# A change to a kernel

A Trainium2 kernel in raw Bass. Each change is traced through the code before it is run; then its result is given, and at the end why.

## The inputs

The reference program's inputs, by name, type and shape:

~~~text
dense_ctx: float32 [2048, 16]
ids: int32 [2048, 32]
tbl_0: float32 [1000, 64]
tbl_1: float32 [1000, 64]
tbl_2: float32 [1000, 64]
tbl_3: float32 [1250, 64]
tbl_4: float32 [1250, 64]
tbl_5: float32 [1250, 64]
tbl_6: float32 [1250, 64]
tbl_7: float32 [1000, 64]
tbl_8: float32 [12500, 64]
tbl_9: float32 [125000, 64]
tbl_10: float32 [1250, 64]
tbl_11: float32 [1250, 64]
tbl_12: float32 [1000, 64]
tbl_13: float32 [1000, 64]
tbl_14: float32 [12500, 64]
tbl_15: float32 [125000, 64]
tbl_16: float32 [1250, 64]
tbl_17: float32 [125000, 64]
tbl_18: float32 [1250, 64]
tbl_19: float32 [12500, 64]
tbl_20: float32 [1250, 64]
tbl_21: float32 [12500, 64]
tbl_22: float32 [12500, 64]
tbl_23: float32 [1250, 64]
tbl_24: float32 [1000, 64]
tbl_25: float32 [1250, 64]
tbl_26: float32 [1000, 64]
tbl_27: float32 [1250, 64]
tbl_28: float32 [1250, 64]
tbl_29: float32 [12500, 64]
tbl_30: float32 [1250, 64]
tbl_31: float32 [1250, 64]
W_top1: float32 [512, 512]
b_top1: float32 [512]
W_top2: float32 [512, 256]
b_top2: float32 [256]
W_top3: float32 [256, 1]
L0_rec_kernel: float32 [64, 496, 64]
~~~

## The kernel

This version passes the check below.

~~~python
import numpy as np
import concourse.bass as bass
import concourse.mybir as mybir
from contextlib import ExitStack
F32 = mybir.dt.float32
F32R = mybir.dt.float32r
I32 = mybir.dt.int32
ALU = mybir.AluOpType
ACT = mybir.ActivationFunctionType
P = 128
B, FIELDS, D = 2048, 32, 64
DENSE = 16
H1, H2 = 512, 256
CHUNK = 512
CHUNKS = B // CHUNK
TILES = CHUNK // P
IDS_HALF = FIELDS // 2
GROUPS = [(j, k) for j in range(1, FIELDS) for k in range((j + 1) // 2)]
NG = len(GROUPS)
PAIRS = NG // 2
QUADS = NG // 4
BLOCKS = 2 * NG // P
QUADS_PER_BLOCK = QUADS // BLOCKS
FIRST = {j: GROUPS.index((j, 0)) for j in range(1, FIELDS)}
LAST = {j: FIRST[j] + (j + 1) // 2 - 1 for j in range(1, FIELDS)}
K_BLOCK = 1024
K_BLOCKS = NG * P // K_BLOCK
LANDING = 8
PRODUCT_SLOTS = 4
def transpose_before_pair(f):
    return 0 if f <= 2 else FIRST[f - 1] // 2 + 1
def z_row(q):
    return P * (q // 64) + 32 * (q % 4) + 2 * (q % 64 // 4)
def build(nc, ids, dense_t, tables, kern, w1, b1, w2, b2, w3, out):
    z_dram = nc.dram_tensor("z_scratch", [CHUNKS, BLOCKS, P, CHUNK], F32, kind="Internal").ap()
    ctx = ExitStack()
    with ctx:
        def sem(name):
            return ctx.enter_context(nc.semaphore(name))
        def sb(name, shape, dt=F32, on=ctx):
            return on.enter_context(nc.sbuf_tensor(name, shape, dt))
        selector = sb("selector", [P, 62])
        identity = sb("identity", [P, P])
        b1_sb = sb("b1_sb", [P, H1 // P])
        b2_sb = sb("b2_sb", [P, H2 // P])
        w3_sb = sb("w3_sb", [P, H2 // P])
        ids_sb = [sb(f"ids_sb{h}", [P, TILES, IDS_HALF], I32) for h in range(2)]
        pair_phase = ExitStack()
        k_split = sb("k_split", [P, NG * P], F32R, pair_phase)
        xt = sb("xt", [P, FIELDS // 2, CHUNK], F32, pair_phase)
        x_hi = sb("x_hi", [P, 2, CHUNK], F32R, pair_phase)
        x_lo = sb("x_lo", [P, 2, CHUNK], F32R, pair_phase)
        landing = sb("landing", [P, LANDING, TILES, D], F32, pair_phase)
        product = sb("product", [P, PRODUCT_SLOTS, 2, CHUNK], F32, pair_phase)
        k_raw = product[:, 0:2].rearrange("p a b n -> p a (b n)")
        doubled = sb("doubled", [P, 2, TILES, 2, D], F32, pair_phase)
        z_stage = sb("z_stage", [P, CHUNK], F32, pair_phase)
        pair_phase.close()
        mlp_phase = ExitStack()
        w1_sb = sb("w1_sb", [P, H1 // P, H1], F32, mlp_phase)
        w2_sb = sb("w2_sb", [P, H1 // P, H2], F32, mlp_phase)
        z_sb = sb("z_sb", [P, CHUNKS, BLOCKS, CHUNK], F32, mlp_phase)
        h1_sb = sb("h1_sb", [P, 2, H1 // P, CHUNK], F32, mlp_phase)
        h2_sb = sb("h2_sb", [P, CHUNKS, H2 // P, CHUNK], F32, mlp_phase)
        y_sb = sb("y_sb", [P, CHUNK], F32, mlp_phase)
        mlp_phase.close()
        mlp_bytes = 4 * (4 * H1 + 4 * H2 + CHUNKS * BLOCKS * CHUNK + 2 * 4 * CHUNK + CHUNKS * 2 * CHUNK + CHUNK)
        mlp_free_pair = -(-mlp_bytes // (4 * P)) // 2 + 1
        t_ps = ctx.enter_context(nc.psum_tensor("t_ps", [P, 2, 2, CHUNK], F32))
        x_ps = ctx.enter_context(nc.psum_tensor("x_ps", [P, 2, CHUNK], F32))
        z_ps = ctx.enter_context(nc.psum_tensor("z_ps", [P, 2, CHUNK], F32))
        ids_loaded = [sem(f"ids_loaded{h}") for h in range(2)]
        gathered = [sem(f"gathered{s}") for s in range(LANDING)]
        doubles_made = sem("doubles_made")
        transposed = sem("transposed")
        lo_made = sem("lo_made")
        xt_copied = sem("xt_copied")
        t_done = sem("t_done")
        products_done = sem("products_done")
        summed = sem("summed")
        z_copied = sem("z_copied")
        z_stored = sem("z_stored")
        k_loaded = [sem(f"k_loaded{s}") for s in range(2)]
        k_rounded = sem("k_rounded")
        k_split_done = sem("k_split_done")
        fields_started = sem("fields_started")
        identity_zeroed = sem("identity_zeroed")
        selector_zeroed = sem("selector_zeroed")
        constants = sem("constants")
        small_loaded = sem("small_loaded")
        w_loaded = sem("w_loaded")
        z_loaded = [sem(f"z_loaded{c}") for c in range(CHUNKS)]
        dense_loaded = [sem(f"dense_loaded{c}") for c in range(CHUNKS)]
        l1_done = sem("l1_done")
        h1_made = sem("h1_made")
        l2_done = sem("l2_done")
        h2_made = sem("h2_made")
        l3_done = sem("l3_done")
        y_made = sem("y_made")
        y_stored = sem("y_stored")
        block = ctx.enter_context(nc.Block())
        @block.sync
        def _(sp):
            def load_ids(c, h):
                rows = ids[bass.ds(c * CHUNK, CHUNK), h * IDS_HALF:(h + 1) * IDS_HALF]
                sp.dma_start(ids_sb[h][:], rows.rearrange("(t p) f -> p t f", p=P)).then_inc(ids_loaded[h], 16)
            load_ids(0, 0)
            load_ids(0, 1)
            for n in range(K_BLOCKS):
                if n >= 2:
                    sp.wait_ge(k_split_done, n - 1)
                for half in range(2):
                    sp.dma_start(k_raw[half * D:(half + 1) * D, n % 2, :],
                                 kern[:, n * K_BLOCK:(n + 1) * K_BLOCK]).then_inc(k_loaded[n % 2], 16)
            sp.dma_start(b1_sb[:], b1.rearrange("(p m) -> p m", p=P)).then_inc(small_loaded, 16)
            sp.dma_start(b2_sb[:], b2.rearrange("(p m) -> p m", p=P)).then_inc(small_loaded, 16)
            sp.dma_start(w3_sb[:], w3.rearrange("(p m) -> p m", p=P)).then_inc(small_loaded, 16)
            def chunk(c, more):
                for b in range(BLOCKS):
                    sp.wait_ge(z_copied, (c + 1) * BLOCKS + b + 1)
                    sp.dma_start(z_dram[bass.ds(c, 1), b].rearrange("a p n -> (a p) n"), z_stage[:])\
                      .then_inc(z_stored, 16)
                    if more and b == 0:
                        sp.wait_ge(transposed, (c + 1) * FIELDS + IDS_HALF)
                        load_ids(c + 1, 0)
                if more:
                    sp.wait_ge(transposed, (c + 2) * FIELDS)
                    load_ids(c + 1, 1)
            with sp.Fori(0, CHUNKS - 1) as c:
                chunk(c, True)
            chunk(CHUNKS - 1, False)
            sp.wait_ge(y_made, CHUNKS)
            sp.dma_start(out.rearrange("(c n) o -> c (n o)", c=CHUNKS), y_sb[0:97:32, :]).then_inc(y_stored, 16)
            sp.wait_ge(y_stored, 16)
        @block.gpsimd
        def _(pool):
            pool.memset(identity[:], 0.0).then_inc(identity_zeroed, 1)
            pool.wait_ge(identity_zeroed, 1)
            pool.affine_select(out=identity[:], in_=identity[:], compare_op=ALU.not_equal, fill=1.0, base=0,
                               pattern=[[-1, P]], channel_multiplier=1).then_inc(constants, 1)
            with pool.Fori(0, CHUNKS) as c:
                for f in range(FIELDS):
                    h, col = f // IDS_HALF, f % IDS_HALF
                    if col == 0:
                        pool.wait_ge(ids_loaded[h], (c + 1) * 16)
                    pool.wait_ge(doubles_made, (c + 1) * FIELDS + f - LANDING + 1)
                    pool.sem_inc(fields_started, 1)
                    for t in range(TILES):
                        pool.indirect_dma_start(
                            out=landing[:, f % LANDING, t, :], out_offset=None, in_=tables[f][:, :],
                            in_offset=bass.IndirectOffsetOnAxis(ap=ids_sb[h][:, t, col:col + 1], axis=0),
                        ).then_inc(gathered[f % LANDING], 16)
            pool.wait_ge(t_done, CHUNKS * PAIRS + mlp_free_pair)
            pool.dma_start(w1_sb[:], w1.rearrange("(k p) n -> p k n", p=P)).then_inc(w_loaded, 16)
            pool.dma_start(w2_sb[:], w2.rearrange("(k p) n -> p k n", p=P)).then_inc(w_loaded, 16)
            def load_z(c):
                pool.wait_ge(z_stored, 16 * BLOCKS * (c + 1))
                pool.dma_start(z_sb[:, c], z_dram[c].rearrange("b p n -> p b n")).then_inc(z_loaded[c], 16)
            def load_dense(c):
                pool.wait_ge(z_loaded[c], 16)
                for m in range(DENSE):
                    row = z_row(LAST[2 * m + 1]) + 1
                    pool.dma_start(z_sb[row % P:row % P + 1, c, row // P, :],
                                 dense_t[m:m + 1, c * CHUNK:(c + 1) * CHUNK]).then_inc(dense_loaded[c], 16)
            for c in range(CHUNKS - 1):
                load_z(c)
            for c in range(CHUNKS - 1):
                load_dense(c)
            load_z(CHUNKS - 1)
            load_dense(CHUNKS - 1)
        @block.tensor
        def _(pe):
            pe.sem_inc(transposed, FIELDS)
            pe.sem_inc(t_done, PAIRS)
            pe.sem_inc(summed, QUADS)
            pe.wait_ge(constants, 3)
            def transpose_field(c, f):
                pe.wait_ge(doubles_made, (c + 1) * FIELDS + f + 1)
                pe.wait_ge(xt_copied, (c + 1) * FIELDS + f - 1)
                pe.wait_ge(lo_made, (c + 1) * (FIELDS - 1) + (f - 2 if f >= 2 else f - 1))
                for t in range(TILES):
                    last = pe.transpose(x_ps[:, f % 2, t * P:(t + 1) * P],
                                        doubled[:, f % 2, t].rearrange("p a d -> p (a d)"), identity[:])
                last.then_inc(transposed, 1)
            def contract_pair(c, p):
                pe.wait_ge(products_done, (c + 1) * PAIRS + p - 1)
                for g in range(2):
                    q = 2 * p + g
                    j, k = GROUPS[q]
                    if k == 0:
                        pe.wait_ge(lo_made, (c + 1) * (FIELDS - 1) + j)
                    if q % (K_BLOCK // P) == 0:
                        pe.wait_ge(k_split_done, q // (K_BLOCK // P) + 1)
                    w = k_split[:, q * P:(q + 1) * P]
                    pe.matmul(t_ps[:, p % 2, g, :], w, x_hi[:, j % 2, :], start=True, stop=False)
                    last = pe.matmul(t_ps[:, p % 2, g, :], w, x_lo[:, j % 2, :], start=False, stop=True)
                last.then_inc(t_done, 1)
            def sum_quad(c, Q):
                b, r = Q // QUADS_PER_BLOCK, Q % QUADS_PER_BLOCK
                if r == 0:
                    pe.wait_ge(z_copied, (c + 1) * BLOCKS + b - 1)
                pe.wait_ge(products_done, (c + 1) * PAIRS + 2 * Q + 2)
                for s in range(4):
                    last = pe.matmul(z_ps[32 * s:32 * s + 32, b % 2, :], selector[:, 30 - 2 * r:62 - 2 * r],
                                     product[:, (2 * Q + s // 2) % PRODUCT_SLOTS, s % 2, :],
                                     start=(r == 0), stop=(r == QUADS_PER_BLOCK - 1), skip_group_check=True)
                last.then_inc(summed, 1)
            with pe.Fori(0, CHUNKS) as c:
                for p in range(PAIRS):
                    for f in range(FIELDS):
                        if transpose_before_pair(f) == p:
                            transpose_field(c, f)
                    contract_pair(c, p)
                    if p % 2 and p > 1:
                        sum_quad(c, p // 2 - 1)
                sum_quad(c, QUADS - 1)
            pe.wait_ge(w_loaded, 32)
            pe.wait_ge(small_loaded, 48)
            def layer1(c):
                pe.wait_ge(z_loaded[c], 16)
                pe.wait_ge(dense_loaded[c], 16 * DENSE)
                for m in range(H1 // P):
                    if c:
                        pe.wait_ge(h1_made, (c - 1) * 4 + m + 1)
                    for k in range(BLOCKS):
                        last = pe.matmul(t_ps[:, m // 2, m % 2, :], w1_sb[:, k, m * P:(m + 1) * P],
                                         z_sb[:, c, k, :], start=(k == 0), stop=(k == BLOCKS - 1))
                    last.then_inc(l1_done, 1)
            def layer2(c):
                pe.wait_ge(h1_made, (c + 1) * 4)
                for m in range(H2 // P):
                    if c:
                        pe.wait_ge(h2_made, (c - 1) * 2 + m + 1)
                    for k in range(H1 // P):
                        last = pe.matmul(x_ps[:, m, :], w2_sb[:, k, m * P:(m + 1) * P],
                                         h1_sb[:, c % 2, k, :], start=(k == 0), stop=(k == H1 // P - 1))
                    last.then_inc(l2_done, 1)
            layer1(0)
            for c in range(CHUNKS):
                if c + 1 < CHUNKS:
                    layer1(c + 1)
                layer2(c)
            pe.wait_ge(h2_made, CHUNKS * 2)
            pe.wait_ge(z_copied, (CHUNKS + 1) * BLOCKS)
            for k in range(H2 // P):
                for c in range(CHUNKS):
                    last = pe.matmul(z_ps[32 * c:32 * c + 1, 0, :], w3_sb[:, k:k + 1], h2_sb[:, c, k, :],
                                     start=(k == 0), stop=(k == H2 // P - 1), skip_group_check=True)
            last.then_inc(l3_done, 1)
        @block.scalar
        def _(act):
            act.sem_inc(doubles_made, FIELDS)
            act.sem_inc(xt_copied, FIELDS)
            act.sem_inc(z_copied, BLOCKS)
            for n in range(K_BLOCKS):
                act.wait_ge(k_loaded[n % 2], 32 * (n // 2 + 1))
                act.activation(k_split[:, n * K_BLOCK:(n + 1) * K_BLOCK], k_raw[:, n % 2, :], ACT.Copy)\
                   .then_inc(k_rounded, 1)
            def double_field(c, f):
                act.wait_ge(gathered[f % LANDING], (c * (FIELDS // LANDING) + f // LANDING + 1) * 16 * TILES)
                act.wait_ge(transposed, (c + 1) * FIELDS + f - 1)
                rows = landing[:, f % LANDING].rearrange("p t (a d) -> p t a d", a=1).to_broadcast((P, TILES, 2, D))
                act.activation(doubled[:, f % 2], rows, ACT.Copy).then_inc(doubles_made, 1)
            def take_field(c, f):
                half = slice(D * (f % 2), D * (f % 2) + D)
                act.wait_ge(transposed, (c + 1) * FIELDS + f + 1)
                if f:
                    if f >= 3:
                        act.wait_ge(t_done, (c + 1) * PAIRS + LAST[f - 2] // 2 + 1)
                    else:
                        act.wait_ge(t_done, c * PAIRS + LAST[f + FIELDS - 2 if f == 1 else FIELDS - 2] // 2 + 1)
                    act.activation(x_hi[:, f % 2, :], x_ps[:, f % 2, :], ACT.Copy)
                act.wait_ge(products_done, c * PAIRS + (FIRST[FIELDS - 1] + f // 2) // 2 + 1)
                act.activation(xt[half, f // 2, :], x_ps[half, f % 2, :], ACT.Copy).then_inc(xt_copied, 1)
            def take_block(c, b):
                act.wait_ge(summed, (c + 1) * QUADS + (b + 1) * QUADS_PER_BLOCK)
                if b:
                    act.wait_ge(z_stored, (c * BLOCKS + b) * 16)
                else:
                    act.wait_ge(z_stored, c * BLOCKS * 16)
                act.activation(z_stage[:], z_ps[:, b % 2, :], ACT.Copy).then_inc(z_copied, 1)
            with act.Fori(0, CHUNKS) as c:
                double_field(c, 0)
                double_field(c, 1)
                for p in range(PAIRS):
                    for f in range(FIELDS):
                        if transpose_before_pair(f) == p:
                            take_field(c, f)
                            if f + 2 < FIELDS:
                                double_field(c, f + 2)
                    if p % (2 * QUADS_PER_BLOCK) == 1 and p > 1:
                        take_block(c, p // (2 * QUADS_PER_BLOCK) - 1)
                take_block(c, BLOCKS - 1)
            act.wait_ge(small_loaded, 48)
            def hidden1(c):
                for m in range(H1 // P):
                    act.wait_ge(l1_done, c * 4 + m + 1)
                    if c >= 2 and m == 0:
                        act.wait_ge(l2_done, (c - 1) * 2)
                    act.activation(h1_sb[:, c % 2, m, :], t_ps[:, m // 2, m % 2, :], ACT.Relu,
                                   bias=b1_sb[:, m:m + 1]).then_inc(h1_made, 1)
            def hidden2(c):
                for m in range(H2 // P):
                    act.wait_ge(l2_done, c * 2 + m + 1)
                    act.activation(h2_sb[:, c, m, :], x_ps[:, m, :], ACT.Relu,
                                   bias=b2_sb[:, m:m + 1]).then_inc(h2_made, 1)
            hidden1(0)
            for c in range(CHUNKS):
                if c + 1 < CHUNKS:
                    hidden1(c + 1)
                hidden2(c)
        @block.vector
        def _(dve):
            dve.memset(selector[:], 0.0).then_inc(selector_zeroed, 1)
            dve.wait_ge(selector_zeroed, 1)
            dve.memset(selector[0:D, 30:31], 1.0).then_inc(constants, 1)
            dve.memset(selector[D:P, 31:32], 1.0).then_inc(constants, 1)
            dve.sem_inc(lo_made, FIELDS - 1)
            dve.sem_inc(products_done, PAIRS)
            for n in range(K_BLOCKS):
                dve.wait_ge(k_rounded, n + 1)
                cols = slice(n * K_BLOCK, (n + 1) * K_BLOCK)
                dve.tensor_tensor(k_split[D:P, cols], k_raw[D:P, n % 2, :], k_split[D:P, cols].bitcast(F32),
                                  op=ALU.subtract).then_inc(k_split_done, 1)
            def take_field(c, f):
                dve.wait_ge(xt_copied, (c + 1) * FIELDS + f + 1)
                dve.tensor_tensor(x_lo[:, f % 2, :], x_ps[:, f % 2, :], x_hi[:, f % 2, :].bitcast(F32),
                                  op=ALU.subtract).then_inc(lo_made, 1)
            def multiply_pair(c, p):
                q = 2 * p
                (j, k), (j2, k2) = GROUPS[q], GROUPS[q + 1]
                if k == 0 or k2 == 0:
                    dve.wait_ge(xt_copied, (c + 1) * FIELDS + (j2 if k2 == 0 else j) + 1)
                dve.wait_ge(t_done, (c + 1) * PAIRS + p + 1)
                dve.wait_ge(summed, (c + 1) * QUADS + p // 2 - 1)
                slot = p % PRODUCT_SLOTS
                if j == j2:
                    last = dve.tensor_tensor(product[:, slot], t_ps[:, p % 2], xt[:, k:k + 2, :], op=ALU.mult)
                else:
                    dve.tensor_tensor(product[:, slot, 0], t_ps[:, p % 2, 0], xt[:, k, :], op=ALU.mult)
                    last = dve.tensor_tensor(product[:, slot, 1], t_ps[:, p % 2, 1], xt[:, k2, :], op=ALU.mult)
                last.then_inc(products_done, 1)
            with dve.Fori(0, CHUNKS) as c:
                for p in range(PAIRS):
                    for f in range(1, FIELDS):
                        if transpose_before_pair(f) == p:
                            take_field(c, f)
                    multiply_pair(c, p)
            dve.wait_ge(l3_done, 1)
            for c in range(CHUNKS):
                dve.tensor_copy(y_sb[32 * c:32 * c + 1, :], z_ps[32 * c:32 * c + 1, 0, :]).then_inc(y_made, 1)
def pair_index(i, j):
    return i * (FIELDS - 1) - i * (i - 1) // 2 + (j - i - 1)
def kernel(**inputs):
    import concourse.bacc as bacc
    from concourse.bass_utils import run_bass_kernel_spmd
    k_in = np.asarray(inputs["L0_rec_kernel"])
    kern = np.zeros((D, NG, 2, D), k_in.dtype)
    w1_in = np.asarray(inputs["W_top1"])
    w1 = np.zeros_like(w1_in)
    for q, (j, k) in enumerate(GROUPS):
        for h in range(2):
            row = z_row(q) + h
            if 2 * k + h < j:
                n = pair_index(2 * k + h, j)
                kern[:, q, h] = k_in[:, n]
                w1[row] = w1_in[n]
            else:
                w1[row] = w1_in[FIELDS * (FIELDS - 1) // 2 + k]
    arrays = {
        "ids": np.ascontiguousarray(inputs["ids"]),
        "dense_t": np.ascontiguousarray(np.asarray(inputs["dense_ctx"]).T),
        "kern": kern.reshape(D, NG * P),
        "w1": w1,
        "b1": np.ascontiguousarray(np.asarray(inputs["b_top1"]).reshape(-1, P).T).reshape(-1),
        "w2": np.ascontiguousarray(inputs["W_top2"]),
        "b2": np.ascontiguousarray(np.asarray(inputs["b_top2"]).reshape(-1, P).T).reshape(-1),
        "w3": np.ascontiguousarray(np.asarray(inputs["W_top3"]).reshape(-1, P).T).reshape(-1),
    }
    for f in range(FIELDS):
        arrays[f"tbl_{f}"] = np.ascontiguousarray(inputs[f"tbl_{f}"])
    nc = bacc.Bacc("TRN2", target_bir_lowering=False, num_devices=1)
    ap = {n: nc.dram_tensor(n, a.shape, mybir.dt.from_np(a.dtype), kind="ExternalInput").ap()
          for n, a in arrays.items()}
    out = nc.dram_tensor("y", (B, 1), F32, kind="ExternalOutput").ap()
    build(nc, ap["ids"], ap["dense_t"], [ap[f"tbl_{f}"] for f in range(FIELDS)], ap["kern"],
          ap["w1"], ap["b1"], ap["w2"], ap["b2"], ap["w3"], out)
    r = run_bass_kernel_spmd(nc, [arrays], core_ids=[0])
    return r.results[0]["y"]
~~~

## The check

Each version is built for the chip and then run in the instruction-level simulator with its race detector on. The run must end, and the outputs must be finite and agree with the reference within bounds. A version can fail by a data race, a semaphore race, a deadlock, NaN or inf, wrong values, a read of memory that it has not written, or a refusal by the build. The simulator fills memory that was never written with NaN and refuses most reads of bytes that still belong to an earlier tile.

## Change 1, to the kernel above

~~~diff
--- before.py
+++ after.py
@@ -15,22 +15,67 @@
 CHUNKS = B // CHUNK
 TILES = CHUNK // P
 IDS_HALF = FIELDS // 2
-GROUPS = [(j, k) for j in range(1, FIELDS) for k in range((j + 1) // 2)]
+PREFETCHED = 8
+def groups_in_order():
+    steps = {j: [(j, k) for k in range((j + 1) // 2)] for j in range(1, FIELDS)}
+    low = PREFETCHED // 2
+    order = [g for j in range(1, FIELDS - 2) for g in steps[j]]
+    order += [g for k in range(low) for g in ((FIELDS - 2, k), (FIELDS - 1, k))]
+    return order + steps[FIELDS - 2][low:] + steps[FIELDS - 1][low:]
+GROUPS = groups_in_order()
 NG = len(GROUPS)
-PAIRS = NG // 2
 QUADS = NG // 4
+EARLY = sum((j + 1) // 2 for j in range(1, PREFETCHED)) // 4
+LATE = QUADS - EARLY
 BLOCKS = 2 * NG // P
 QUADS_PER_BLOCK = QUADS // BLOCKS
-FIRST = {j: GROUPS.index((j, 0)) for j in range(1, FIELDS)}
-LAST = {j: FIRST[j] + (j + 1) // 2 - 1 for j in range(1, FIELDS)}
-K_BLOCK = 1024
-K_BLOCKS = NG * P // K_BLOCK
-LANDING = 8
+LATE_QUADS = [(0, q) for q in range(EARLY, QUADS)]
+BODY = LATE_QUADS[:-2] + [(1, 0)] + LATE_QUADS[-2:] + [(1, q) for q in range(1, EARLY)]
+LAST_BODY = LATE_QUADS
+NEXT_FIELDS = {LATE - 7: 0, LATE - 6: 1, LATE - 1: 2, LATE: 3, LATE + 1: 4}
+PREPARED = len(NEXT_FIELDS)
+def first_unit(j):
+    return (GROUPS.index((j, 0)) // 4) - EARLY
+def last_unit(j):
+    return (GROUPS.index((j, (j - 1) // 2)) // 4) - EARLY
+FIELD_UNIT = {m: max(first_unit(2 * m) - 3, last_unit(2 * m - 3) + 1 if m > PREPARED else 0)
+              for m in range(PREPARED, FIELDS // 2)}
+K_COLS = 4 * P
+K_AHEAD = 16
+LANDING = 4
 PRODUCT_SLOTS = 4
-def transpose_before_pair(f):
-    return 0 if f <= 2 else FIRST[f - 1] // 2 + 1
+LO_BEHIND = 1
+X_SLOTS = 4
+def x_slot(f):
+    return f - 1 if f < 4 else f % X_SLOTS
+def x_slot_before(f):
+    order = [g for g in range(f - 1, 0, -1)] + [g for g in range(FIELDS - 1, f - 1, -1)]
+    return next((g, g >= f) for g in order if x_slot(g) == x_slot(f))
 def z_row(q):
     return P * (q // 64) + 32 * (q % 4) + 2 * (q % 64 // 4)
+def quads_before(c, q):
+    if q >= EARLY:
+        body = LAST_BODY if isinstance(c, int) and c == CHUNKS - 1 else BODY
+        return c * QUADS + EARLY + body.index((0, q))
+    if isinstance(c, int) and c == 0:
+        return q
+    return (c - 1) * QUADS + EARLY + BODY.index((1, q))
+def items_before(c, q, item=0):
+    return 2 * quads_before(c, q) + item
+def ring_slot(c, q, item, slots):
+    return items_before(c if isinstance(c, int) else 1, q, item) % slots
+def items_through(c, j, k):
+    g = GROUPS.index((j, k))
+    return items_before(c, g // 4, g % 4 // 2) + 1
+def wait(engine, semaphore, value):
+    if not isinstance(value, int) or value > 0:
+        engine.wait_ge(semaphore, value)
+def run_chunks(engine, first, body, last):
+    first()
+    body(0)
+    with engine.Fori(1, CHUNKS - 1) as c:
+        body(c)
+    last(CHUNKS - 1)
 def build(nc, ids, dense_t, tables, kern, w1, b1, w2, b2, w3, out):
     z_dram = nc.dram_tensor("z_scratch", [CHUNKS, BLOCKS, P, CHUNK], F32, kind="Internal").ap()
     ctx = ExitStack()
@@ -48,12 +93,11 @@
         pair_phase = ExitStack()
         k_split = sb("k_split", [P, NG * P], F32R, pair_phase)
         xt = sb("xt", [P, FIELDS // 2, CHUNK], F32, pair_phase)
-        x_hi = sb("x_hi", [P, 2, CHUNK], F32R, pair_phase)
-        x_lo = sb("x_lo", [P, 2, CHUNK], F32R, pair_phase)
-        landing = sb("landing", [P, LANDING, TILES, D], F32, pair_phase)
+        x_hi = sb("x_hi", [P, X_SLOTS, CHUNK], F32R, pair_phase)
+        x_lo = sb("x_lo", [P, X_SLOTS, CHUNK], F32R, pair_phase)
+        landing = sb("landing", [P, LANDING, TILES, 2, D], F32, pair_phase)
         product = sb("product", [P, PRODUCT_SLOTS, 2, CHUNK], F32, pair_phase)
-        k_raw = product[:, 0:2].rearrange("p a b n -> p a (b n)")
-        doubled = sb("doubled", [P, 2, TILES, 2, D], F32, pair_phase)
+        k_raw = sb("k_raw", [P, 2, K_COLS], F32, pair_phase)
         z_stage = sb("z_stage", [P, CHUNK], F32, pair_phase)
         pair_phase.close()
         mlp_phase = ExitStack()
@@ -65,16 +109,18 @@
         y_sb = sb("y_sb", [P, CHUNK], F32, mlp_phase)
         mlp_phase.close()
         mlp_bytes = 4 * (4 * H1 + 4 * H2 + CHUNKS * BLOCKS * CHUNK + 2 * 4 * CHUNK + CHUNKS * 2 * CHUNK + CHUNK)
-        mlp_free_pair = -(-mlp_bytes // (4 * P)) // 2 + 1
+        mlp_quads = -(-mlp_bytes // (4 * K_COLS))
         t_ps = ctx.enter_context(nc.psum_tensor("t_ps", [P, 2, 2, CHUNK], F32))
         x_ps = ctx.enter_context(nc.psum_tensor("x_ps", [P, 2, CHUNK], F32))
         z_ps = ctx.enter_context(nc.psum_tensor("z_ps", [P, 2, CHUNK], F32))
         ids_loaded = [sem(f"ids_loaded{h}") for h in range(2)]
         gathered = [sem(f"gathered{s}") for s in range(LANDING)]
-        doubles_made = sem("doubles_made")
+        fields_started = sem("fields_started")
         transposed = sem("transposed")
+        xt_copied = sem("xt_copied")
+        hi_made = sem("hi_made")
         lo_made = sem("lo_made")
-        xt_copied = sem("xt_copied")
+        x_ready = sem("x_ready")
         t_done = sem("t_done")
         products_done = sem("products_done")
         summed = sem("summed")
@@ -83,7 +129,6 @@
         k_loaded = [sem(f"k_loaded{s}") for s in range(2)]
         k_rounded = sem("k_rounded")
         k_split_done = sem("k_split_done")
-        fields_started = sem("fields_started")
         identity_zeroed = sem("identity_zeroed")
         selector_zeroed = sem("selector_zeroed")
         constants = sem("constants")
@@ -104,31 +149,40 @@
             def load_ids(c, h):
                 rows = ids[bass.ds(c * CHUNK, CHUNK), h * IDS_HALF:(h + 1) * IDS_HALF]
                 sp.dma_start(ids_sb[h][:], rows.rearrange("(t p) f -> p t f", p=P)).then_inc(ids_loaded[h], 16)
-            load_ids(0, 0)
-            load_ids(0, 1)
-            for n in range(K_BLOCKS):
-                if n >= 2:
-                    sp.wait_ge(k_split_done, n - 1)
+            def load_k(q):
+                wait(sp, k_split_done, q - 1)
                 for half in range(2):
-                    sp.dma_start(k_raw[half * D:(half + 1) * D, n % 2, :],
-                                 kern[:, n * K_BLOCK:(n + 1) * K_BLOCK]).then_inc(k_loaded[n % 2], 16)
-            sp.dma_start(b1_sb[:], b1.rearrange("(p m) -> p m", p=P)).then_inc(small_loaded, 16)
-            sp.dma_start(b2_sb[:], b2.rearrange("(p m) -> p m", p=P)).then_inc(small_loaded, 16)
-            sp.dma_start(w3_sb[:], w3.rearrange("(p m) -> p m", p=P)).then_inc(small_loaded, 16)
-            def chunk(c, more):
+                    sp.dma_start(k_raw[half * D:(half + 1) * D, q % 2, :],
+                                 kern[:, q * K_COLS:(q + 1) * K_COLS]).then_inc(k_loaded[q % 2], 16)
+            def store_block(c, b):
+                sp.wait_ge(z_copied, c * BLOCKS + b + 1)
+                sp.dma_start(z_dram[bass.ds(c, 1), b].rearrange("a p n -> (a p) n"), z_stage[:])\
+                  .then_inc(z_stored, 16)
+            def start():
+                load_ids(0, 0)
+                load_ids(0, 1)
+                for q in range(K_AHEAD):
+                    load_k(q)
+                sp.dma_start(b1_sb[:], b1.rearrange("(p m) -> p m", p=P)).then_inc(small_loaded, 16)
+                sp.dma_start(b2_sb[:], b2.rearrange("(p m) -> p m", p=P)).then_inc(small_loaded, 16)
+                sp.dma_start(w3_sb[:], w3.rearrange("(p m) -> p m", p=P)).then_inc(small_loaded, 16)
+            def body(c):
+                for q in range(EARLY, QUADS + 2):
+                    if isinstance(c, int) and c == 0 and q - EARLY + K_AHEAD < QUADS:
+                        load_k(q - EARLY + K_AHEAD)
+                    if (q - 1) % QUADS_PER_BLOCK == 0 and q > QUADS_PER_BLOCK:
+                        b = (q - 1) // QUADS_PER_BLOCK - 1
+                        store_block(c, b)
+                        if b == 0:
+                            sp.wait_ge(transposed, c * (FIELDS // 2) + IDS_HALF // 2)
+                            load_ids(c + 1, 0)
+                        if b == BLOCKS - 1:
+                            sp.wait_ge(transposed, (c + 1) * (FIELDS // 2))
+                            load_ids(c + 1, 1)
+            def last(c):
                 for b in range(BLOCKS):
-                    sp.wait_ge(z_copied, (c + 1) * BLOCKS + b + 1)
-                    sp.dma_start(z_dram[bass.ds(c, 1), b].rearrange("a p n -> (a p) n"), z_stage[:])\
-                      .then_inc(z_stored, 16)
-                    if more and b == 0:
-                        sp.wait_ge(transposed, (c + 1) * FIELDS + IDS_HALF)
-                        load_ids(c + 1, 0)
-                if more:
-                    sp.wait_ge(transposed, (c + 2) * FIELDS)
-                    load_ids(c + 1, 1)
-            with sp.Fori(0, CHUNKS - 1) as c:
-                chunk(c, True)
-            chunk(CHUNKS - 1, False)
+                    store_block(c, b)
+            run_chunks(sp, start, body, last)
             sp.wait_ge(y_made, CHUNKS)
             sp.dma_start(out.rearrange("(c n) o -> c (n o)", c=CHUNKS), y_sb[0:97:32, :]).then_inc(y_stored, 16)
             sp.wait_ge(y_stored, 16)
@@ -138,19 +192,24 @@
             pool.wait_ge(identity_zeroed, 1)
             pool.affine_select(out=identity[:], in_=identity[:], compare_op=ALU.not_equal, fill=1.0, base=0,
                                pattern=[[-1, P]], channel_multiplier=1).then_inc(constants, 1)
-            with pool.Fori(0, CHUNKS) as c:
-                for f in range(FIELDS):
-                    h, col = f // IDS_HALF, f % IDS_HALF
-                    if col == 0:
+            def gather_chunk(c):
+                for m in range(FIELDS // 2):
+                    h = 2 * m // IDS_HALF
+                    if 2 * m % IDS_HALF == 0:
                         pool.wait_ge(ids_loaded[h], (c + 1) * 16)
-                    pool.wait_ge(doubles_made, (c + 1) * FIELDS + f - LANDING + 1)
+                    wait(pool, transposed, c * (FIELDS // 2) + m - LANDING + 1)
                     pool.sem_inc(fields_started, 1)
-                    for t in range(TILES):
-                        pool.indirect_dma_start(
-                            out=landing[:, f % LANDING, t, :], out_offset=None, in_=tables[f][:, :],
-                            in_offset=bass.IndirectOffsetOnAxis(ap=ids_sb[h][:, t, col:col + 1], axis=0),
-                        ).then_inc(gathered[f % LANDING], 16)
-            pool.wait_ge(t_done, CHUNKS * PAIRS + mlp_free_pair)
+                    for a in range(2):
+                        col = (2 * m + a) % IDS_HALF
+                        for t in range(TILES):
+                            pool.indirect_dma_start(
+                                out=landing[:, m % LANDING, t, a, :], out_offset=None, in_=tables[2 * m + a][:, :],
+                                in_offset=bass.IndirectOffsetOnAxis(ap=ids_sb[h][:, t, col:col + 1], axis=0),
+                            ).then_inc(gathered[m % LANDING], 16)
+            gather_chunk(0)
+            with pool.Fori(1, CHUNKS) as c:
+                gather_chunk(c)
+            pool.wait_ge(t_done, items_before(CHUNKS - 1, mlp_quads, 1) + 1)
             pool.dma_start(w1_sb[:], w1.rearrange("(k p) n -> p k n", p=P)).then_inc(w_loaded, 16)
             pool.dma_start(w2_sb[:], w2.rearrange("(k p) n -> p k n", p=P)).then_inc(w_loaded, 16)
             def load_z(c):
@@ -159,9 +218,9 @@
             def load_dense(c):
                 pool.wait_ge(z_loaded[c], 16)
                 for m in range(DENSE):
-                    row = z_row(LAST[2 * m + 1]) + 1
+                    row = z_row(GROUPS.index((2 * m + 1, m))) + 1
                     pool.dma_start(z_sb[row % P:row % P + 1, c, row // P, :],
-                                 dense_t[m:m + 1, c * CHUNK:(c + 1) * CHUNK]).then_inc(dense_loaded[c], 16)
+                                   dense_t[m:m + 1, c * CHUNK:(c + 1) * CHUNK]).then_inc(dense_loaded[c], 16)
             for c in range(CHUNKS - 1):
                 load_z(c)
             for c in range(CHUNKS - 1):
@@ -170,50 +229,63 @@
             load_dense(CHUNKS - 1)
         @block.tensor
         def _(pe):
-            pe.sem_inc(transposed, FIELDS)
-            pe.sem_inc(t_done, PAIRS)
-            pe.sem_inc(summed, QUADS)
             pe.wait_ge(constants, 3)
-            def transpose_field(c, f):
-                pe.wait_ge(doubles_made, (c + 1) * FIELDS + f + 1)
-                pe.wait_ge(xt_copied, (c + 1) * FIELDS + f - 1)
-                pe.wait_ge(lo_made, (c + 1) * (FIELDS - 1) + (f - 2 if f >= 2 else f - 1))
+            def transpose_fields(c, m):
+                pe.wait_ge(gathered[m % LANDING], (c * (FIELDS // 2 // LANDING) + m // LANDING + 1) * 16 * 2 * TILES)
+                wait(pe, hi_made, c * (FIELDS - 1) + (2 * m - 3 if m >= 2 else 2 * m - 2))
                 for t in range(TILES):
-                    last = pe.transpose(x_ps[:, f % 2, t * P:(t + 1) * P],
-                                        doubled[:, f % 2, t].rearrange("p a d -> p (a d)"), identity[:])
+                    last = pe.transpose(x_ps[:, m % 2, t * P:(t + 1) * P],
+                                        landing[:, m % LANDING, t].rearrange("p a d -> p (a d)"), identity[:])
                 last.then_inc(transposed, 1)
-            def contract_pair(c, p):
-                pe.wait_ge(products_done, (c + 1) * PAIRS + p - 1)
+            def contract_item(c, q, item):
+                before = items_before(c, q, item)
+                wait(pe, products_done, before - 1)
+                if isinstance(c, int) and c == 0 and item == 0:
+                    pe.wait_ge(k_split_done, q + 1)
+                slot = ring_slot(c, q, item, 2)
                 for g in range(2):
-                    q = 2 * p + g
-                    j, k = GROUPS[q]
+                    n = 4 * q + 2 * item + g
+                    j, k = GROUPS[n]
                     if k == 0:
-                        pe.wait_ge(lo_made, (c + 1) * (FIELDS - 1) + j)
-                    if q % (K_BLOCK // P) == 0:
-                        pe.wait_ge(k_split_done, q // (K_BLOCK // P) + 1)
-                    w = k_split[:, q * P:(q + 1) * P]
-                    pe.matmul(t_ps[:, p % 2, g, :], w, x_hi[:, j % 2, :], start=True, stop=False)
-                    last = pe.matmul(t_ps[:, p % 2, g, :], w, x_lo[:, j % 2, :], start=False, stop=True)
+                        pe.wait_ge(x_ready, c * (FIELDS - 1) + j)
+                    w = k_split[:, n * P:(n + 1) * P]
+                    pe.matmul(t_ps[:, slot, g, :], w, x_hi[:, x_slot(j), :], start=True, stop=False)
+                    last = pe.matmul(t_ps[:, slot, g, :], w, x_lo[:, x_slot(j), :], start=False, stop=True)
                 last.then_inc(t_done, 1)
-            def sum_quad(c, Q):
-                b, r = Q // QUADS_PER_BLOCK, Q % QUADS_PER_BLOCK
+            def sum_quad(c, q):
+                b, r = q // QUADS_PER_BLOCK, q % QUADS_PER_BLOCK
                 if r == 0:
-                    pe.wait_ge(z_copied, (c + 1) * BLOCKS + b - 1)
-                pe.wait_ge(products_done, (c + 1) * PAIRS + 2 * Q + 2)
+                    wait(pe, z_copied, c * BLOCKS + b - 1)
+                pe.wait_ge(products_done, items_before(c, q) + 2)
                 for s in range(4):
                     last = pe.matmul(z_ps[32 * s:32 * s + 32, b % 2, :], selector[:, 30 - 2 * r:62 - 2 * r],
-                                     product[:, (2 * Q + s // 2) % PRODUCT_SLOTS, s % 2, :],
+                                     product[:, ring_slot(c, q, s // 2, PRODUCT_SLOTS), s % 2, :],
                                      start=(r == 0), stop=(r == QUADS_PER_BLOCK - 1), skip_group_check=True)
                 last.then_inc(summed, 1)
-            with pe.Fori(0, CHUNKS) as c:
-                for p in range(PAIRS):
-                    for f in range(FIELDS):
-                        if transpose_before_pair(f) == p:
-                            transpose_field(c, f)
-                    contract_pair(c, p)
-                    if p % 2 and p > 1:
-                        sum_quad(c, p // 2 - 1)
-                sum_quad(c, QUADS - 1)
+            def start():
+                transpose_fields(0, 0)
+                transpose_fields(0, 1)
+                for q in range(EARLY):
+                    if q + 2 < PREPARED:
+                        transpose_fields(0, q + 2)
+                    contract_item(0, q, 0)
+                    contract_item(0, q, 1)
+                    if q:
+                        sum_quad(0, q - 1)
+            def body(c, quads=BODY):
+                behind = (c, EARLY - 1)
+                for u, (dc, q) in enumerate(quads):
+                    for m in (m for m in FIELD_UNIT if FIELD_UNIT[m] == u):
+                        transpose_fields(c, m)
+                    if quads is BODY and u in NEXT_FIELDS:
+                        transpose_fields(c + 1, NEXT_FIELDS[u])
+                    contract_item(c + dc, q, 0)
+                    contract_item(c + dc, q, 1)
+                    sum_quad(*behind)
+                    behind = (c + dc, q)
+                if quads is LAST_BODY:
+                    sum_quad(*behind)
+            run_chunks(pe, start, body, lambda c: body(c, LAST_BODY))
             pe.wait_ge(w_loaded, 32)
             pe.wait_ge(small_loaded, 48)
             def layer1(c):
@@ -241,7 +313,7 @@
                     layer1(c + 1)
                 layer2(c)
             pe.wait_ge(h2_made, CHUNKS * 2)
-            pe.wait_ge(z_copied, (CHUNKS + 1) * BLOCKS)
+            pe.wait_ge(z_copied, CHUNKS * BLOCKS)
             for k in range(H2 // P):
                 for c in range(CHUNKS):
                     last = pe.matmul(z_ps[32 * c:32 * c + 1, 0, :], w3_sb[:, k:k + 1], h2_sb[:, c, k, :],
@@ -249,48 +321,53 @@
             last.then_inc(l3_done, 1)
         @block.scalar
         def _(act):
-            act.sem_inc(doubles_made, FIELDS)
-            act.sem_inc(xt_copied, FIELDS)
-            act.sem_inc(z_copied, BLOCKS)
-            for n in range(K_BLOCKS):
-                act.wait_ge(k_loaded[n % 2], 32 * (n // 2 + 1))
-                act.activation(k_split[:, n * K_BLOCK:(n + 1) * K_BLOCK], k_raw[:, n % 2, :], ACT.Copy)\
+            def round_k(q):
+                act.wait_ge(k_loaded[q % 2], 32 * (q // 2 + 1))
+                act.activation(k_split[:, q * K_COLS:(q + 1) * K_COLS], k_raw[:, q % 2, :], ACT.Copy)\
                    .then_inc(k_rounded, 1)
-            def double_field(c, f):
-                act.wait_ge(gathered[f % LANDING], (c * (FIELDS // LANDING) + f // LANDING + 1) * 16 * TILES)
-                act.wait_ge(transposed, (c + 1) * FIELDS + f - 1)
-                rows = landing[:, f % LANDING].rearrange("p t (a d) -> p t a d", a=1).to_broadcast((P, TILES, 2, D))
-                act.activation(doubled[:, f % 2], rows, ACT.Copy).then_inc(doubles_made, 1)
-            def take_field(c, f):
-                half = slice(D * (f % 2), D * (f % 2) + D)
-                act.wait_ge(transposed, (c + 1) * FIELDS + f + 1)
-                if f:
-                    if f >= 3:
-                        act.wait_ge(t_done, (c + 1) * PAIRS + LAST[f - 2] // 2 + 1)
-                    else:
-                        act.wait_ge(t_done, c * PAIRS + LAST[f + FIELDS - 2 if f == 1 else FIELDS - 2] // 2 + 1)
-                    act.activation(x_hi[:, f % 2, :], x_ps[:, f % 2, :], ACT.Copy)
-                act.wait_ge(products_done, c * PAIRS + (FIRST[FIELDS - 1] + f // 2) // 2 + 1)
-                act.activation(xt[half, f // 2, :], x_ps[half, f % 2, :], ACT.Copy).then_inc(xt_copied, 1)
+            def take_fields(c, m):
+                act.wait_ge(transposed, c * (FIELDS // 2) + m + 1)
+                if not (isinstance(c, int) and c == 0):
+                    act.wait_ge(products_done, items_through(c - 1, FIELDS - 1, m))
+                act.activation(xt[:, m, :], x_ps[:, m % 2, :], ACT.Copy).then_inc(xt_copied, 1)
+                fields = [f for f in (2 * m, 2 * m + 1) if f]
+                for f in fields:
+                    g, earlier = x_slot_before(f)
+                    if not earlier:
+                        act.wait_ge(t_done, items_through(c, g, (g - 1) // 2))
+                    elif not (isinstance(c, int) and c == 0):
+                        act.wait_ge(t_done, items_through(c - 1, g, (g - 1) // 2))
+                    own = slice(D * (f % 2), D * (f % 2) + D)
+                    act.activation(x_hi[0:D, x_slot(f), :], x_ps[own, m % 2, :], ACT.Copy)
+                    act.activation(x_hi[D:P, x_slot(f), :], x_ps[own, m % 2, :], ACT.Copy).then_inc(hi_made, 1)
+                for f in fields:
+                    act.wait_ge(lo_made, c * (FIELDS - 1) + f)
+                    own = slice(D * (f % 2), D * (f % 2) + D)
+                    other = slice(D - D * (f % 2), P - D * (f % 2))
+                    act.activation(x_lo[other, x_slot(f), :], x_lo[own, x_slot(f), :].bitcast(F32), ACT.Copy)\
+                       .then_inc(x_ready, 1)
             def take_block(c, b):
-                act.wait_ge(summed, (c + 1) * QUADS + (b + 1) * QUADS_PER_BLOCK)
-                if b:
-                    act.wait_ge(z_stored, (c * BLOCKS + b) * 16)
-                else:
-                    act.wait_ge(z_stored, c * BLOCKS * 16)
+                act.wait_ge(summed, quads_before(c, (b + 1) * QUADS_PER_BLOCK - 1) + 1)
+                wait(act, z_stored, (c * BLOCKS + b) * 16)
                 act.activation(z_stage[:], z_ps[:, b % 2, :], ACT.Copy).then_inc(z_copied, 1)
-            with act.Fori(0, CHUNKS) as c:
-                double_field(c, 0)
-                double_field(c, 1)
-                for p in range(PAIRS):
-                    for f in range(FIELDS):
-                        if transpose_before_pair(f) == p:
-                            take_field(c, f)
-                            if f + 2 < FIELDS:
-                                double_field(c, f + 2)
-                    if p % (2 * QUADS_PER_BLOCK) == 1 and p > 1:
-                        take_block(c, p // (2 * QUADS_PER_BLOCK) - 1)
-                take_block(c, BLOCKS - 1)
+            def start():
+                for q in range(K_AHEAD):
+                    round_k(q)
+                for m in range(PREPARED):
+                    take_fields(0, m)
+            def body(c, quads=BODY):
+                for u, (dc, q) in enumerate(quads):
+                    if isinstance(c, int) and c == 0 and K_AHEAD + u < QUADS:
+                        round_k(K_AHEAD + u)
+                    for m in (m for m in FIELD_UNIT if FIELD_UNIT[m] == u):
+                        take_fields(c, m)
+                    if quads is BODY and u in NEXT_FIELDS:
+                        take_fields(c + 1, NEXT_FIELDS[u])
+                    if u and quads[u - 1][0] == 0 and quads[u - 1][1] % QUADS_PER_BLOCK == QUADS_PER_BLOCK - 1:
+                        take_block(c, quads[u - 1][1] // QUADS_PER_BLOCK)
+                if quads is LAST_BODY:
+                    take_block(c, BLOCKS - 1)
+            run_chunks(act, start, body, lambda c: body(c, LAST_BODY))
             act.wait_ge(small_loaded, 48)
             def hidden1(c):
                 for m in range(H1 // P):
@@ -315,37 +392,52 @@
             dve.wait_ge(selector_zeroed, 1)
             dve.memset(selector[0:D, 30:31], 1.0).then_inc(constants, 1)
             dve.memset(selector[D:P, 31:32], 1.0).then_inc(constants, 1)
-            dve.sem_inc(lo_made, FIELDS - 1)
-            dve.sem_inc(products_done, PAIRS)
-            for n in range(K_BLOCKS):
-                dve.wait_ge(k_rounded, n + 1)
-                cols = slice(n * K_BLOCK, (n + 1) * K_BLOCK)
-                dve.tensor_tensor(k_split[D:P, cols], k_raw[D:P, n % 2, :], k_split[D:P, cols].bitcast(F32),
+            def split_k(q):
+                dve.wait_ge(k_rounded, q + 1)
+                cols = slice(q * K_COLS, (q + 1) * K_COLS)
+                dve.tensor_tensor(k_split[D:P, cols], k_raw[D:P, q % 2, :], k_split[D:P, cols].bitcast(F32),
                                   op=ALU.subtract).then_inc(k_split_done, 1)
             def take_field(c, f):
-                dve.wait_ge(xt_copied, (c + 1) * FIELDS + f + 1)
-                dve.tensor_tensor(x_lo[:, f % 2, :], x_ps[:, f % 2, :], x_hi[:, f % 2, :].bitcast(F32),
-                                  op=ALU.subtract).then_inc(lo_made, 1)
-            def multiply_pair(c, p):
-                q = 2 * p
-                (j, k), (j2, k2) = GROUPS[q], GROUPS[q + 1]
+                if f:
+                    own = slice(D * (f % 2), D * (f % 2) + D)
+                    dve.wait_ge(hi_made, c * (FIELDS - 1) + f)
+                    dve.tensor_tensor(x_lo[own, x_slot(f), :], xt[own, f // 2, :],
+                                      x_hi[own, x_slot(f), :].bitcast(F32), op=ALU.subtract).then_inc(lo_made, 1)
+            def multiply_item(c, q, item):
+                (j, k), (j2, k2) = GROUPS[4 * q + 2 * item], GROUPS[4 * q + 2 * item + 1]
                 if k == 0 or k2 == 0:
-                    dve.wait_ge(xt_copied, (c + 1) * FIELDS + (j2 if k2 == 0 else j) + 1)
-                dve.wait_ge(t_done, (c + 1) * PAIRS + p + 1)
-                dve.wait_ge(summed, (c + 1) * QUADS + p // 2 - 1)
-                slot = p % PRODUCT_SLOTS
-                if j == j2:
-                    last = dve.tensor_tensor(product[:, slot], t_ps[:, p % 2], xt[:, k:k + 2, :], op=ALU.mult)
+                    dve.wait_ge(xt_copied, c * (FIELDS // 2) + max(j, j2) // 2 + 1)
+                dve.wait_ge(t_done, items_before(c, q, item) + 1)
+                wait(dve, summed, quads_before(c, q) - 1)
+                t_slot, slot = ring_slot(c, q, item, 2), ring_slot(c, q, item, PRODUCT_SLOTS)
+                if k2 == k + 1:
+                    last = dve.tensor_tensor(product[:, slot], t_ps[:, t_slot], xt[:, k:k + 2, :], op=ALU.mult)
                 else:
-                    dve.tensor_tensor(product[:, slot, 0], t_ps[:, p % 2, 0], xt[:, k, :], op=ALU.mult)
-                    last = dve.tensor_tensor(product[:, slot, 1], t_ps[:, p % 2, 1], xt[:, k2, :], op=ALU.mult)
+                    dve.tensor_tensor(product[:, slot, 0], t_ps[:, t_slot, 0], xt[:, k, :], op=ALU.mult)
+                    last = dve.tensor_tensor(product[:, slot, 1], t_ps[:, t_slot, 1], xt[:, k2, :], op=ALU.mult)
                 last.then_inc(products_done, 1)
-            with dve.Fori(0, CHUNKS) as c:
-                for p in range(PAIRS):
-                    for f in range(1, FIELDS):
-                        if transpose_before_pair(f) == p:
-                            take_field(c, f)
-                    multiply_pair(c, p)
+            def start():
+                for q in range(K_AHEAD):
+                    split_k(q)
+                for f in range(4):
+                    take_field(0, f)
+                for q in range(EARLY):
+                    multiply_item(0, q, 0)
+                    multiply_item(0, q, 1)
+                    if q + 2 < PREPARED:
+                        take_field(0, 2 * q + 4)
+                        take_field(0, 2 * q + 5)
+            def body(c, quads=BODY):
+                for u, (dc, q) in enumerate(quads):
+                    for item in range(2):
+                        for m in (m for m in FIELD_UNIT if FIELD_UNIT[m] == u - LO_BEHIND):
+                            take_field(c, 2 * m + item)
+                        if quads is BODY and u - LO_BEHIND in NEXT_FIELDS:
+                            take_field(c + 1, 2 * NEXT_FIELDS[u - LO_BEHIND] + item)
+                        multiply_item(c + dc, q, item)
+                    if isinstance(c, int) and c == 0 and K_AHEAD + u < QUADS:
+                        split_k(K_AHEAD + u)
+            run_chunks(dve, start, body, lambda c: body(c, LAST_BODY))
             dve.wait_ge(l3_done, 1)
             for c in range(CHUNKS):
                 dve.tensor_copy(y_sb[32 * c:32 * c + 1, :], z_ps[32 * c:32 * c + 1, 0, :]).then_inc(y_made, 1)
~~~

### Trace

**Step 1. Hunks in order.**
- Constants: `GROUPS` is reordered (fields 30 and 31 interleaved for k 0..3). New: `EARLY`, `BODY`, `NEXT_FIELDS`, `FIELD_UNIT`, `x_slot`, and counting helpers without start offsets.
- SBUF: `x_hi` and `x_lo` get 4 slots, `landing` holds field pairs in 4 slots, `k_raw` is separate, `doubled` goes.
- Semaphores: `hi_made` and `x_ready` are new, `doubles_made` goes.
- SP: K loads per quad, spread over body 0; z stores and ids reloads are re-placed.
- Pool: pairs gathered into `landing`, throttled by `transposed`; MLP weights wait for a `t_done` count.
- PE: one transpose group per field pair; items of two groups; early quads of chunk c+1 run in body c.
- ACT: xt, hi, and a copy of lo to the other half. DVE: lo from xt, lagging by `LO_BEHIND`; K splits are spread.

**Step 2. Numbers.** NG = 256, QUADS = 64, EARLY = 16 // 4 = 4, LATE = 60. `BODY`: u 0..57 are quads 4..61, u 58 is (1,0), u 59 and 60 are quads 62 and 63, u 61..63 are (1,1)..(1,3). That makes 64 entries. `NEXT_FIELDS` = {53:0, 54:1, 59:2, 60:3, 61:4}. Fields 1..29 fill groups 0..224; the interleave is 225..232; (30,4)..(30,14) is 233..243; (31,4)..(31,15) is 244..255.

**Step 3. Space.** Bytes per partition: `k_split` 131072, `xt` 32768, `x_hi` 8192, `x_lo` 8192, `landing` 8192, `product` 16384, `k_raw` 4096, `z_stage` 2048, together 210944. Constants: 248 + 512 + 16 + 8 + 8 + 512 = 1304. The total is 212248 against about 208 KiB in the Trainium skill's "SBUF — State Buffer", so a few hundred bytes remain. It is tight but fits. The MLP overlay is 79872 bytes, 39 quads of K; the wait names quad 39 of the last chunk, after quads 0..38.

**Step 4. Counting.** Is `quads_before` continuous? Chunk 1 q 3: 0 + 4 + 63 = 67. Chunk 1 q 4: 64 + 4 + 0 = 68. Body 0 ends after 4 + 64 = 68 quads, so it agrees. A symbolic c shifts items by 128, a multiple of 4, so `ring_slot` with c = 1 holds.

**Step 5. x_ps.** The slot for m was last used by m-2. `hi_made` at 2m-3 covers its fields; for m = 0 the count c*31-2 covers m = 14, and for m = 1 the count c*31 covers m = 15. DVE no longer reads `x_ps`. The reuse is ordered.

**Step 6. xt.** ACT overwrites `xt[:, m]` after `items_through(c - 1, FIELDS - 1, m)`. In the new order (31,m) follows every other (j,m). The item (31,0),(30,1) takes the `k2 == k + 1` branch and pairs xt[0] and xt[1] correctly. DVE's lo read precedes the `lo_made` that ACT awaits.

**Step 7. Operands.** DVE's lo subtraction has both SBUF inputs at `own`, the same start quadrant. ACT shifts 64 partitions between input and output, starting at 0 or 64; the Trainium skill gives no rule against it in the printed pages. Dim 0 still steps one row.

**Step 8. First trips.** `start`: PE transposes m 0, 1, 2 before quad 0. ACT's m = 2 waits for item 0 (f 4 follows field 1 and f 5 follows field 2). Quad 0 needs `x_ready` 3, given before that. For f 9 the previous holder is 5, last at group 8, quad 2 item 0, needing only `x_ready` 6. DVE takes fields 8 and 9 after quad 2. No cycle.

**Step 9. Middle trips.** `FIELD_UNIT` = 0, 3, 5, 9, 13, 18, 23, 29, 35, 42, 49 for m 5..15. For m = 6, field 13 follows field 9, last group 24, quad 6, u = 2, before u = 3. DVE takes it at u 4; field 12 is first used at quad 9, u = 5. For m = 15: u 49, lo at u 50, first use quad 56, u = 52. These closed, because each previous holder ends before the unit where ACT takes the new pair.

**Step 10. Next-chunk fields at u 53..55 of body 0.** m = 0 at u 53: field 1 (slot 0) follows field 28, last group 209, quad 52, u = 48. Fine. m = 1 at u 54: field 2 (slot 1) follows 29, group 224, quad 56, u = 52. Fine.

Field 3: `x_slot(3)` = 2. `x_slot_before(3)` tries 2 and 1 (slots 1 and 0), then 31 (slot 3), then 30 (30 % 4 = 2), so it returns (30, True). ACT executes `act.wait_ge(t_done, items_through(c - 1, g, (g - 1) // 2))` with chunk 0, (30,14) = group 243, quad 60, item 1. The value is 2 * (4 + 56) + 1 + 1 = 122. That item belongs to u 56, two units after u 54. Does anything before it need field 3's hi?

**Step 11. The DVE side.** At u = 55, `u - LO_BEHIND` = 54 is in `NEXT_FIELDS`. With item = 1 the loop calls `take_field(1, 3)` before `multiply_item(0, 59, 1)`. That call executes `dve.wait_ge(hi_made, c * (FIELDS - 1) + f)` = 34. `hi_made` counts 31 for chunk 0, 32 for field 1, 33 for field 2; 34 comes only from field 3's second activation, behind ACT's wait for `t_done` 122. At this point DVE has finished 2 * (4 + 55) + 1 = 119 products.

**Step 12. The PE side.** The 122nd `t_done` comes from `contract_item(0, 60, 1)`, whose `before` is 121. It first executes `wait(pe, products_done, before - 1)`, value 120. DVE holds 119 and cannot add the 120th, because that is `multiply_item(0, 59, 1)`, queued behind `take_field(1, 3)`. The cycle: ACT waits for `t_done` 122, PE waits for `products_done` 120, DVE waits for `hi_made` 34. All three semaphores have no other increments.

**Step 13. Can a start offset loosen it?** The old `sem_inc` offsets are removed from `t_done` and `products_done`, and the new formulas carry none. `wait` skips only non-positive values. No slack exists.

**Step 14. Remaining places.** SP: `load_k(29)` is issued before the store of block 0, while ACT takes that block at u 12, before needing K quad 30 at u 14; no earlier cycle. ids reload waits for transposed 8 (m = 7, u = 5), after the gathers landed. z banks: quad (1,0) starts bank 0 after block 2 is copied (`z_copied` 3) while block 3 stays in bank 1. ACT's u 61 wait for group 8 (PE u 62) comes before DVE's take at u 62: field 9 is taken before item 1, after item 0's product, and contracting (1,2) item 0 needs only quad (1,1)'s first product. That one has slack.

**Step 15. Weighing.** The cycle at u 54..56 of body 0 is fixed by in-order queues and counts, so every schedule meets it, before any output. The narrow margin in space is only a possible refusal. The forecast is a hang in the first chunk's body.

Verdict before the run: it deadlocks (chance of passing: 3 in 100).

### Result

The version deadlocked.

~~~text
DeadlockException: Deadlock detected!
simulate(): machine quiescent with 34 timeline(s) still parked — deadlock:
  core 0 I-2396: parked on SemWait { wait: SyncWait { sync_type: semaphore, id: 113, ant_name: Some("products_done"), wait_mode: sem_ge_imm, wait_value: Some(120), wait_reg: None }, receive_overhead_ns: 29 }
  core 0 I-256: parked on SemWait { wait: SyncWait { sync_type: semaphore, id: 115, ant_name: Some("z_copied"), wait_mode: sem_ge_imm, wait_value: Some(4), wait_reg: None }, receive_overhead_ns: 0 }
  core 0 I-5751: parked on SemWait { wait: SyncWait { sync_type: semaphore, id: 112, ant_name: Some("t_done"), wait_mode: sem_ge_imm, wait_value: Some(122), wait_reg: None }, receive_overhead_ns: 8 }
[cut]
~~~

## Trying a fix

Steps 10 to 12 found it. I-2396's `products_done` 120 is PE's wait and I-5751's `t_done` 122 is ACT's wait for field 3; DVE's `hi_made` 34 is likely among the cut lines. `LATE - 6` in `NEXT_FIELDS` schedules pair 1 one unit too early.

~~~diff
--- before.py
+++ after.py
@@ -33,5 +33,5 @@
 BODY = LATE_QUADS[:-2] + [(1, 0)] + LATE_QUADS[-2:] + [(1, q) for q in range(1, EARLY)]
 LAST_BODY = LATE_QUADS
-NEXT_FIELDS = {LATE - 7: 0, LATE - 6: 1, LATE - 1: 2, LATE: 3, LATE + 1: 4}
+NEXT_FIELDS = {LATE - 7: 0, LATE - 5: 1, LATE - 1: 2, LATE: 3, LATE + 1: 4}
 PREPARED = len(NEXT_FIELDS)
 def first_unit(j):
~~~

Pair 1 moves to u 55, so DVE asks for field 3 at u 56, item 1, with 121 products done; PE needs only 120 for `t_done` 122. Field 3 is first used at u 58. Field 7 waits for `t_done` 130, which needs 128 products, while DVE holds 131. Space is unchanged. The risk is a race or wrong value in later units that the hang hid. Chance of passing: 83 in 100.

The patched version passed the check.

The passing run bears out the forecast; the patched version was not run on a chip. The patch cures the fault: field 3's wait is now reached after the product that PE needs. It gives up one unit of lead for pair 1, three units before u 58 instead of four. Holding back DVE's `take_field(c + 1, 3)` alone would also break the cycle by the counts. DVE's `hi_made` wait comes from the code, not from a printed line.

## Why change 1 failed

A wait may stand in an in-order queue only if the work that satisfies it needs nothing queued behind that wait. The rule comes from the code's counts plus in-order queues. The Trainium skill's "PSUM — Partial Sum Buffer" states strict FIFO for ScalarE and VectorE, and in-order matmuls. Before the change, DVE queued all of a chunk's `multiply_pair` calls ahead of the next chunk's `take_field`. A chip would hang too (not run).

The trace in hindsight. The forecast was right, and steps 10 to 12 decided it; their counts hold when recounted. The total of step 3 also recounts (212248), and the run shows that the build accepted it. Step 7 does not show what allows ACT's 64-partition shift. The build and the simulator's pass of the patched version raise no objection to it, which settles nothing about a chip. Step 14's slack for field 9 at u 61 and 62 is borne out, since the patched version leaves that order as it was and passes. The run showed no second fault behind the hang.

To carry over. When a change prefetches the next chunk's fields at fixed units, find for each field the last use of its buffer slot. Then check that no work on the path to that use is queued behind a wait for the prefetched result, field by field rather than pair by pair.
